# A change to a kernel

A Trainium2 kernel in raw Bass for eight cores. Each change is traced through the code before it is run; then its result is given, and at the end why.

## The kernel

This version passes the check below. Parts that the changes do not touch are left out, as marked.

~~~python
from contextlib import ExitStack
import numpy as np
import concourse.bass as bass
from concourse import mybir
F32 = mybir.dt.float32
F32R = mybir.dt.float32r
BF16 = mybir.dt.bfloat16
I32 = mybir.dt.int32
U32 = mybir.dt.uint32
ALU = mybir.AluOpType
ACT = mybir.ActivationFunctionType
AX = mybir.AxisListType
P = 128
B = 8
S = 256
D = 256
NT = S // P
NF = D // P
H = 16
DH = D // H
G = P // (2 * DH)
NE = 8
FE = 1024
# ... lines 24 to 28 left out
HALF = 64
FIRST, SECOND, GUARD, MASK_ROW, THIRD = 0, DH, 2 * DH, 2 * DH + 2, 3 * DH
# ... lines 31 to 34 left out
LB = P + P // LD
UNIT = 4 * NF * D
# ... lines 37 to 43 stand in the diff
ROWS = {"L0s": ["L0_xattn_sa_bv", "L0_xattn_sa_bo", "L0_xattn_ln1_g", "L0_xattn_ln1_b"],
        "L0c": ["L0_xattn_ca_bv", "L0_xattn_ca_bo", "L0_xattn_ln2_g", "L0_xattn_ln2_b"],
# ... lines 46 to 67 left out
for _n, _k in [(n, NF) for n in COLS] + [("L0_xattn_ffn_b1", 8), ("L3_xattn_ffn_b1", 8),
                                         ("experts", NE * FE // P), ("router_w", NF * NE), ("router_b", NE),
                                         ("iota", NE), ("key_ones", 1), ("query_ones", 1), ("even", 1), ("odd", 1), ("heads", 2 * 2 * G), ("ident", P),
                                         ("blocks", LB)]:
    COFF[_n] = _o
# ... lines 73 to 89 stand in the diff
    "L1c": dict(front=11, turned=3, queries=6, message=6, product=1),
    "L1df": dict(front=12, turned=3),
# ... lines 92 to 95 left out
def piece(x):
    return slice(x * PIECE, (x + 1) * PIECE)
class Mark:
    def __init__(self, sem, base):
        self.sem, self.base = sem, base
    def at(self, k):
        return self.sem, self.base + k
class Core:
    def __init__(self, nc, ctx, d):
        self.nc, self.ctx, self.d = nc, ctx, d
        sb = lambda n, s, t=F32: ctx.enter_context(nc.sbuf_tensor(n, s, t))
# ... lines 107 to 123 left out
        self.hi = [sb(f"w_hi{i}", [P, UNIT], F32R) for i in range(HI_SLOTS)]
        self.rows = [sb(f"rows{i}", [P, MAXROWS, D]) for i in range(ROW_SLOTS)]
        self.cols = sb("cols", [P, NCOLS])
        self.sel = sb("sel", [P, 4, G, P], F32R)
        self.ident = self.cols[:, COFF["ident"]:COFF["ident"] + P]
        self.ident_heads = self.ident.rearrange("p (g i x) -> p g i x", g=G, i=2)
        self.ident_bf = sb("ident_bf", [P, P], BF16)
        self.still = self.ident_bf[:, :].unsqueeze(1).broadcast_to([P, 2 * S // P, P])
        self.eps = sb("eps", [P, 1])
# ... lines 133 to 142 stand in the diff
        self.qh = sb("qh", [P, NF, S], F32R)
        self.ql = sb("ql", [P, NF, S], F32R)
        self.kh = sb("kh", [P, NF, S], F32R)
        self.kl = sb("kl", [P, NF, S], F32R)
        self.xh, self.xl = self.qh, self.ql
# ... lines 148 to 154 stand in the diff
        self.rcp_sums = sb("rcp_sums", [P, NF, NT, 2 * G])
        self.on = sb("on", [P, NF, S])
# ... lines 157 to 170 left out
        self.psum = ctx.enter_context(nc.psum_tensor("psum", [P, 8, 512], F32))
        self.unit_in = [self.mark(f"unit_in{i}", 0) for i in range(RING)]
        self.unit_done = {}
    def mark(self, name, k):
        if name not in self.sems:
            self.sems[name] = self.ctx.enter_context(self.nc.semaphore(name))
            self.counts[name] = 0
        m = Mark(self.sems[name], self.counts[name])
        self.counts[name] += k
        return m
    def keep_warm(self, pe, n, bank):
# ... lines 182 to 193 stand in the diff
        return self.psum[:, i, 0:S]
    def col(self, name, j=0):
        c = COFF[name] + j
        return self.cols[:, c:c + 1]
    def unit(self, name):
        return self.ring[UINDEX[name] % RING]
    def unit_ready(self, name):
        i = UINDEX[name]
        return self.unit_in[i % RING].sem, 16 * (i // RING + 1)
# ... lines 203 to 207 left out
class Turn:
    BANKS = 0, 2
    def __init__(self, c, src, ready, out, ln=None, by_tile=True, takes=1):
        self.c, self.src, self.ready, self.out, self.ln = c, src, ready, out, ln
        self.behind = [NT - 1 - t if by_tile else 0 for t in range(NT)]
        self.turned = c.mark("turned", NF)
        self.taken_a = c.mark("turn_taken_act", takes)
        self.taken_v = c.mark("turn_taken_dve", takes)
    def tensor(self, pe):
        c = self.c
        ready, last = self.ready
# ... lines 219 to 246 left out
    def __init__(self, c, src, ready, ln=None):
        super().__init__(c, src, ready, c.xT, ln, takes=1 if ln else 0)
        self.hi_a, self.hi_v = c.mark("turn_hi_act", 1 if ln else NF), c.mark("turn_hi_dve", 1 if ln else 0)
        self.lo = c.mark("turn_lo", NF)
# ... lines 251 to 301 left out
        self.c, self.src, self.from_ = c, src, ready
        self.r = Rstd(c)
        self.normed = c.mark("normed", NT)
        self.ready = self.normed.at(NT)
# ... lines 306 to 321 left out
class Finish:
    def __init__(self, c, kind, layer, state, state_ready, bias, g):
        self.c, self.kind, self.layer, self.state, self.from_, self.bias, self.g = c, kind, layer, state, state_ready, bias, g
# ... lines 325 to 327 left out
        self.ready = self.x_done.at(NT)
# ... lines 329 to 341 left out
    def vector(self, v):
# ... lines 343 to 350 left out
        src = out
        if self.kind == "post":
            src = [c.y[:, t, :] for t in range(NT)]
# ... lines 354 to 366 left out
        for t in range(NT):
            last = c.row(self.layer, self.g + 1) if self.kind == "post" else c.xb[:, t, :]
# ... lines 369 to 384 left out
class Attention:
    Q_BANK, K_BANK = (3, 0), (4, 5)
    SEL_K, SEL_Q = ((6, 7), (4, 5)), ((2, 3), (6, 7))
    ROW_BANKS, GUARD_BANK, COLUMN_BANK, PV_BANK = (0, 1, 2), 3, 4, 6
    LAST_BANK = 1
    BLOCKS = 2 * NF
    HALVES = 2
    UNITS = HALVES * NT
    def __init__(self, c, name, state_ready, bq, bk, kind, g, mask=None, ln=None, kvT=None, kv_ready=None, by_tile=True):
        self.c, self.name, self.bq, self.bk, self.mask = c, name, bq, bk, mask
        self.cross = kvT is not None
# ... lines 396 to 398 left out
        self.kvT, self.kv_ready = kvT if self.cross else c.xT, kv_ready
        n = self.BLOCKS
# ... lines 401 to 409 stand in the diff
        self.neg_rows, self.guards = mk("neg_rows", n), mk("guards", n)
# ... lines 411 to 418 stand in the diff
        self.ready = self.fin.ready
        c.unit_done[name] = self.fin.out_psum.at(NT)
        self.fill = None
# ... lines 422 to 427 stand in the diff
    def step(self, engine):
        if self.fill:
# ... lines 430 to 433 left out
    def q_proj(self, pe, f):
        project_features(self.c, pe, self.c.half(self.Q_BANK[f]), self.c.unit(self.name), 0, D, f, self.c.xT
                         ).then_inc(self.q_psum.sem, 1)
# ... lines 437 to 458 stand in the diff
        if mask is not None:
            part = mask[:, tile, :] if self.mask == "self" else mask[:, :]
            at = slice(0, S) if self.mask == "self" else slice(tile * P, (tile + 1) * P)
            m = pe.matmul(out[:, :, at], self.c.ident_bf[:, :], part.unsqueeze(1).broadcast_to([P, 2, at.stop - at.start]),
                          start=False, stop=True, skip_group_check=True)
# ... lines 464 to 470 stand in the diff
            pe.wait_ge(*self.maxed.at(n - rows + 1))
        elif n == 0:
# ... lines 473 to 493 stand in the diff
            for t in range(NT):
# ... lines 495 to 522 stand in the diff
            pe.wait_ge(*self.vx.at(2))
        if self.fill and b == self.BLOCKS // 2 and k == 0:
            pe.wait_ge(*self.fill_left)
        pe.wait_ge(*self.exps.at(self.UNITS * b + 2 * (k + 1)))
        for g in range(G):
            q = self.queries_of(k)
            m = pe.matmul(self.pv_psum(b, 2 * DH * g)[:, q], c.vx[:, k, f * G + g, i, :],
                          c.e[b % 2][:, k, g, q], start=k == 0, stop=k == NT - 1, tile_position=(0, 2 * DH * g),
                          skip_group_check=True)
        if k == NT - 1:
# ... lines 533 to 550 stand in the diff
        for t in range(NT):
            m = pe.matmul(self.sums_at(f)[:, t, i::2], c.pv_sb[:, f, i, t * P:(t + 1) * P], c.cols[:, a + i:a + 2 * G:2],
                          start=True, stop=True)
        if i:
            m.then_inc(self.sums_psum.sem, 1)
    def product(self, pe, f):
# ... lines 557 to 559 left out
        for t in range(NT):
            a = 3 * NF * D + f * D
            m = pe.matmul(c.half(2 * t), c.on[:, f, t * P:(t + 1) * P], w[:, a:a + D], start=f == 0, stop=f == NF - 1,
                          skip_group_check=True)
# ... lines 564 to 578 left out
    def tensor(self, pe):
# ... lines 580 to 599 left out
        c.keep_warm(pe, WARM[self.name]["split"], 2)
        if not self.cross:
# ... lines 602 to 625 stand in the diff
        c.keep_warm(pe, WARM[self.name]["rows2"], 5)
        self.score_rows(pe, 1, 1, 0)
        pe.wait_ge(*self.qx_a.at(NF))
# ... lines 629 to 633 left out
            self.step("tensor")
# ... lines 635 to 642 stand in the diff
            if b == 0 and not self.cross:
# ... lines 644 to 668 left out
                self.step("tensor")
# ... lines 670 to 685 stand in the diff
            self.next.context_keys(pe, 0)
# ... lines 687 to 691 left out
    def k_split(self, a, f):
        c = self.c
        a.wait_ge(*self.k_psum.at(f + 1))
        a.activation(c.kh[:, f, :], c.half(self.K_BANK[f]), ACT.Identity, bias=c.col(self.bk, f)).then_inc(self.k_hi.sem, 1)
    def q_split(self, a, f):
# ... lines 697 to 711 stand in the diff
            i = a.activation(c.qx[:, f, 0:n, :], self.stack_psum(self.SEL_Q[f][0], n), ACT.Copy)
        i.then_inc(self.qx_a.sem, 1)
    def stack_psum(self, bank, n):
        return self.c.psum[:, bank:bank + n // 2, :].rearrange("p a (g s) -> p (a g) s", s=S)
    def mine(self, f, all_tiles):
        return G if f or all_tiles else G // 2
    def scalar(self, a):
# ... lines 719 to 721 left out
        if self.norm:
# ... lines 723 to 740 stand in the diff
        for b in range(self.BLOCKS):
            if b >= 2:
                a.wait_ge(*self.pv.at(b - 1))
            for k in range(NT):
                for j in range(self.HALVES):
                    a.wait_ge(*self.keyed.at(self.UNITS * b + self.HALVES * k + j + 1))
                    bias = dict(bias=c.key_bias[:, k:k + 1]) if self.mask == "keys" else {}
# ... lines 748 to 755 left out
        if self.next:
# ... lines 757 to 765 stand in the diff
        a.activation(c.pv_sb[:, 1, 1, :], self.pv_psum(self.BLOCKS - 1), ACT.Copy).then_inc(self.weighted.sem, 1)
    def k_rest(self, v, f):
        c = self.c
        v.wait_ge(*self.k_hi.at(f + 1))
        v.scalar_tensor_tensor(c.kl[:, f, :], c.half(self.K_BANK[f]), c.col(self.bk, f), c.kh[:, f, :].bitcast(F32),
                               ALU.add, ALU.subtract).then_inc(self.k_lo.sem, 1)
    def q_rest(self, v, f):
        c = self.c
        v.wait_ge(*self.q_hi.at(f + 1))
        v.scalar_tensor_tensor(c.ql[:, f, :], c.half(self.Q_BANK[f]), c.col(self.bq, f), c.qh[:, f, :].bitcast(F32),
                               ALU.add, ALU.subtract).then_inc(self.q_lo.sem, 1)
    def spread_values(self, v):
# ... lines 778 to 780 left out
        src = c.bank(self.V_BANK).rearrange("p t (u x d) -> p t u x d", x=2, d=DH)
        bv = c.row(self.name, 0).rearrange("p (u x d) -> p u x d", x=2, d=DH)
        for x in range(2):
# ... lines 784 to 821 stand in the diff
        v.wait_ge(*self.sums_psum.at(f + 1))
        v.reciprocal(c.rcp_sums[:, f, :, :], self.sums_at(f)).then_inc(self.rcp.sem, 1)
        v.wait_ge(*self.rcp.at(f + 1))
        v.tensor_copy(c.rcp[:, f, :].rearrange("p (t h d) -> p t h d", t=NT, d=DH),
                      c.rcp_sums[:, f, :, :].unsqueeze(3).broadcast_to([P, NT, 2 * G, DH])).then_inc(self.rcp_spread.sem, 1)
# ... lines 827 to 841 stand in the diff
        self.multiply(v, 1)
    def vector(self, v):
# ... lines 844 to 849 left out
            self.norm.apply(v)
# ... lines 851 to 856 stand in the diff
                self.k_rest(v, f)
# ... lines 858 to 878 left out
        for _ in range(2):
# ... lines 880 to 899 left out
class FeedForward:
# ... lines 901 to 907 stand in the diff
        self.beside = None
        self.after = None
# ... lines 910 to 915 left out
        self.hi, self.lo = c.mark("hidden_hi", self.n), c.mark("hidden_lo", self.n)
        self.full_a, self.full_v = c.mark("hidden_act", self.n // 2), c.mark("hidden_dve", self.n // 2)
        self.fin = Finish(c, kind, name, state, state_ready, bias, g)
        self.ready = self.fin.ready
# ... lines 920 to 924 left out
    def split_ahead(self, pool, m):
        c = self.c
        w = c.unit(self.units[m])
        hi, lo = self.weights(m)
# ... lines 929 to 940 left out
    def tensor(self, pe):
# ... lines 942 to 950 left out
        for j in range(n):
# ... lines 952 to 954 left out
            columns = [slice(k * self.hidden + j * P, k * self.hidden + (j + 1) * P) for k in range(NF)]
# ... lines 956 to 1032 left out
        self.cross = context is not None
        mk = c.mark
# ... lines 1035 to 1045 left out
        self.ready = self.fin.ready
# ... lines 1047 to 1197 left out
        self.turned, self.taken = c.mark("normed_context_turned", 1), c.mark("normed_context_taken", NF)
        self.ready = self.taken.at(NF)
# ... lines 1200 to 1215 left out
class ContextLayers:
# ... lines 1217 to 1220 left out
        mk = lambda name, k: c.mark("context_" + name, k)
        self.psum, self.taken = mk("psum", self.STEPS), mk("taken", self.STEPS)
# ... lines 1223 to 1226 left out
        self.xb, self.scaled, self.done = mk("plus_bias", 2), mk("scaled", 2 * NT), mk("done", 2 * NT)
        self.ready = self.done.at(2 * NT)
        self.bank = c.bank(self.BANK)
# ... lines 1230 to 1354 left out
        for _ in range(4):
            yield
        v.wait_ge(*self.psum.at(5))
        psum = self.bank.rearrange("p a n -> p (a n)")[:, 0:NF * LB].rearrange("p (f n) -> p f n", f=NF)
# ... lines 1359 to 1395 left out
    def end(self, v, i):
# ... lines 1397 to 1410 left out
        for i, (out, mark) in enumerate(((self.kt, self.keys), (self.qT, self.queries))):
# ... lines 1412 to 1427 left out
class Experts:
    NB = FE // P // 2
    BANKS = (3, 4, 5, 1)
# ... lines 1431 to 1433 left out
    def __init__(self, c, state_ready, ln):
# ... lines 1435 to 1437 left out
        mk = c.mark
# ... lines 1439 to 1442 left out
        n = NE * self.NB
        self.hid_psum, self.gelu = mk("expert_hidden_psum", n), mk("gelu", 2 * n)
# ... lines 1445 to 1450 stand in the diff
        self.plan = {}
        counts = {}
        for e in range(NE):
            c.unit_done[f"E{e}1"], c.unit_done[f"E{e}2"] = self.hid_psum.at(self.NB * (e + 1)), self.out.at(e + 1)
            for m in range(2):
                ahead = e < self.AHEAD
                hi, lo = ("pool", "pool") if ahead else ("act", ("dve", "pool")[m])
# ... lines 1458 to 1468 left out
    def make_hi(self, eng, copy, e, m):
        c = self.c
        who, n, _, _ = self.plan[e, m]
        w, lo, hi = self.unit(e, m)
# ... lines 1473 to 1475 left out
    def make_lo(self, eng, e, m, at=slice(0, UNIT)):
        who_hi, n_hi, who, n = self.plan[e, m]
        w, lo, hi = self.unit(e, m)
# ... lines 1479 to 1481 left out
    def split_ahead(self, pool, e, m):
        who_hi, n_hi, who_lo, n_lo = self.plan[e, m]
        w, lo, hi = self.unit(e, m)
# ... lines 1485 to 1500 left out
        _, wl, wh = self.unit(e, 0)
# ... lines 1502 to 1513 left out
        _, wl, wh = self.unit(e, 1)
# ... lines 1515 to 1650 left out
    def gpsimd(self, pool):
        for e in range(self.AHEAD, NE):
            for m in range(2):
# ... lines 1654 to 1659 stand in the diff
    with ExitStack() as ctx:
        c = Core(nc, ctx, d)
        sb = lambda n, s, t=F32: ctx.enter_context(nc.sbuf_tensor(n, s, t))
# ... lines 1663 to 1687 left out
        set_up, mask_set, causal_set = c.mark("constants_set", 3), c.mark("masks_set", 5), c.mark("causal_set", 2)
# ... lines 1689 to 1695 stand in the diff
            if i >= RING:
                sp.wait_ge(*c.unit_done[UNITS[i - RING]])
            sp.dma_start(c.ring[i % RING][:, :], d["weights"][i]).then_inc(c.unit_in[i % RING].sem, 16)
        def load_rows(sp, i):
            name = RLAYERS[i]
            if i >= ROW_SLOTS:
                sp.wait_ge(*layers[RLAYERS[i - ROW_SLOTS]].ready)
            n = len(ROWS[name])
            sem = c.mark(f"rows_in{i % ROW_SLOTS}", 0).sem
            sp.dma_start(c.rows[i % ROW_SLOTS][:, 0:n, :],
                         d["rows"][ROFF[name]:ROFF[name] + n, :].partition_broadcast(P)).then_inc(sem, 16)
        class Start:
            def sync(self, sp):
                sp.dma_start(c.X[:, :, :], d["x"]).then_inc(x_in.sem, 16)
                half = UNIT // 2
                sp.dma_start(c.ring[0][:, 0:half], d["weights"][0][:, 0:half]).then_inc(first_in.sem, 16)
# ... lines 1712 to 1716 left out
            def scalar(self, a):
# ... lines 1718 to 1723 left out
                for which, row in KEY_PLACES:
                    a.activation(c.place(which, row), c.ident_heads, ACT.Copy).then_inc(sel_set[1].sem, 1)
# ... lines 1726 to 1732 left out
            def vector(self, v):
# ... lines 1734 to 1737 left out
                v.tensor_copy(c.ident_bf[:, :], c.ident).then_inc(set_up.sem, 1)
                v.wait_ge(*sel_zero.at(1))
                for which, row in QUERY_PLACES:
# ... lines 1741 to 1746 stand in the diff
                for vo in (c.vo, c.vo_ctx):
                    pool.memset(vo[:, :, :, P:LB], 1.0).then_inc(zeros.sem, 1)
# ... lines 1749 to 1751 left out
            def set_masks(self, v):
                v.wait_ge(*mask_in.at(64))
                for out, src in ((c.mask_q, mi[0]), (c.mask_k, mi[1])):
                    v.tensor_scalar(out[:, :, :], src[:, :, :], 0.0, MASKED, ALU.is_equal, ALU.mult).then_inc(mask_set.sem, 1)
                v.tensor_scalar(c.key_bias[:, :], kc, 0.0, MASKED * SCALE, ALU.is_equal, ALU.mult).then_inc(mask_set.sem, 1)
                v.tensor_scalar(c.key_row[:, 0:S], kr[:, 0:S], 0.0, None, ALU.is_equal).then_inc(mask_set.sem, 1)
                v.tensor_scalar(c.key_row[:, S:S + P], kr[:, S:S + P], 0.0, MASKED, ALU.is_equal, ALU.mult).then_inc(mask_set.sem, 1)
# ... lines 1759 to 1764 left out
            def take_context(self, a):
                a.wait_ge(*ctx_turned.at(1))
                a.activation(c.ctxT[:, :, :], c.bank(1), ACT.Copy).then_inc(ctx_taken.sem, 1)
            def double_context(self, pool):
                pool.wait_ge(*ctx_in.at(16))
                pool.tensor_tensor(c.C[:, :, :], c.ctx_in[:, :, :], c.ctx_in[:, :, :], ALU.add).then_inc(doubled.sem, 1)
                pool.wait_ge(*causal_in.at(32))
                for out, src in ((c.causal_q, causal[0]), (c.causal_k, causal[1])):
                    pool.tensor_copy(out[:, :], src).then_inc(causal_set.sem, 1)
# ... lines 1774 to 1776 left out
        def add(stage):
            stages.append(stage)
            return stage
        l0s = add(Attention(c, "L0s", x_in.at(16), "L0_xattn_sa_bq", "L0_xattn_sa_bk", "post", 2, mask="self", by_tile=False))
        ctxn = ContextNorm(c, ctx_taken.at(1))
        l0c = add(Attention(c, "L0c", l0s.ready, "L0_xattn_ca_bq", "L0_xattn_ca_bk", "post", 2, mask="keys",
                            kvT=c.ctxT, kv_ready=ctx_taken.at(1)))
# ... lines 1784 to 1790 stand in the diff
        l0s.fill_left, l0c.fill_left = context.taken.at(7), context.taken.at(context.STEPS - 1)
# ... lines 1792 to 1805 left out
        moe = add(Experts(c, l2c.ready, ln("L2_xattn_moe_ln")))
        l3s = add(Attention(c, "L3s", moe.ready, "L3_xattn_mmha_wq_b", "L3_xattn_mmha_wk_b", "pre", 0, mask="causal",
                            ln=ln("L3_xattn_ln1")))
# ... lines 1809 to 1814 stand in the diff
        l0s.ahead = [(l0f, 0), (l0f, 1)]
        l2s.ahead = [(moe, 0, 0), (moe, 0, 1)]
        l2c.ahead = [(moe, 1, 0), (moe, 1, 1)]
        l3s.ahead = [(l3f, 0), (l3f, 1)]
# ... lines 1819 to 1821 left out
        with nc.Block() as block:
            @block.sync
            def _(sp):
# ... lines 1825 to 1845 left out
            def _(pe):
# ... lines 1847 to 1852 left out
            def _(a):
# ... lines 1854 to 1857 left out
            def _(v):
# ... lines 1859 to 1862 left out
            def _(pool):
# ... lines 1864 to 1905 left out
    half = lambda rows: np.isin(np.arange(P) % HALF, rows).astype(np.float32).reshape(P, 1)
# ... lines 1907 to 1911 left out
    odd = (np.arange(P) // DH % 2).astype(np.float32).reshape(P, 1)
# ... lines 1913 to 1926 left out
        mask, keys = a["mask_Bx1xSxS2_if1"][b, 0], a["mask_Bx1x1xS2_if1"][b, 0, 0]
# ... lines 1928 to 1939 left out
~~~

## The check

Each version is built for the chip and then run in the instruction-level simulator with its race detector on. The run must end, and the outputs must be finite and agree with the reference within bounds. A version can fail by a data race, a semaphore race, a deadlock, NaN or inf, wrong values, a read of memory that it has not written, or a refusal by the build. The simulator fills memory that was never written with NaN and refuses most reads of bytes that still belong to an earlier tile.

## Change 1, to the kernel above

~~~diff
--- before.py
+++ after.py
@@ -37,7 +37,7 @@
 UNITS = ["L0s", "L0c", "L0f1", "L0f2", "L1e", "L1ef", "L1s", "L1c", "L1df", "L2s", "L2c"] + \
         [f"E{e}{m}" for e in range(NE) for m in "12"] + ["L3s", "L3c", "L3f1", "L3f2"]
 UINDEX = {n: i for i, n in enumerate(UNITS)}
-RING = 7
+RING = 6
 HI_SLOTS = 4
 PIECES = 8
 PIECE = UNIT // PIECES
@@ -73,17 +73,17 @@
     _o += _k
 NCOLS = _o
 WARM = {
-    "L0s": dict(front=0, turned=14, split=1, evac=6, guards=4, rows2=1, rows3=0, loop_start=0, columns=0, block=0, loop=0, end=3,
+    "L0s": dict(front=0, turned=14, split=1, evac=2, guards=4, rows2=1, rows3=0, loop_start=0, columns=0, loop=0, weighted=2,
                 sums=3, spread=3, product=3),
-    "L0c": dict(front=8, turned=3, split=2, evac=5, guards=5, rows2=2, rows3=0, loop_start=0, columns=1, block=2, loop=0, end=3,
+    "L0c": dict(front=8, turned=3, split=2, evac=1, guards=4, rows2=2, rows3=0, loop_start=0, columns=0, loop=0, weighted=2,
                 sums=3, spread=4, product=3),
-    "L2s": dict(front=24, turned=3, split=1, evac=5, guards=2, rows2=0, rows3=1, loop_start=2, columns=0, block=2, loop=2, end=3,
+    "L2s": dict(front=24, turned=3, split=1, evac=1, guards=2, rows2=1, rows3=1, loop_start=0, columns=0, loop=1, weighted=2,
                 sums=3, spread=3, product=3),
-    "L2c": dict(front=4, turned=3, split=2, evac=5, guards=6, rows2=2, rows3=0, loop_start=3, columns=0, block=2, loop=2, end=3,
-                sums=3, spread=4, product=4),
-    "L3s": dict(front=14, turned=3, split=1, evac=5, guards=2, rows2=1, rows3=0, loop_start=2, columns=0, block=2, loop=2, end=3,
+    "L2c": dict(front=4, turned=3, split=2, evac=1, guards=3, rows2=1, rows3=1, loop_start=0, columns=0, loop=1, weighted=2,
+                sums=3, spread=4, product=3),
+    "L3s": dict(front=14, turned=3, split=1, evac=1, guards=2, rows2=1, rows3=1, loop_start=0, columns=0, loop=1, weighted=2,
                 sums=3, spread=3, product=3),
-    "L3c": dict(front=4, turned=3, split=2, evac=5, guards=6, rows2=1, rows3=2, loop_start=3, columns=0, block=2, loop=2, end=3,
+    "L3c": dict(front=4, turned=3, split=2, evac=1, guards=3, rows2=1, rows3=1, loop_start=0, columns=0, loop=1, weighted=2,
                 sums=3, spread=4, product=3),
     "L0f": dict(front=14, turned=3),
     "L1s": dict(front=3, turned=2, queries=2, message=6, product=1),
@@ -133,10 +133,10 @@
         self.exps, self.big = two_kinds("exps_sb", [P, 4 * UNIT])
         tile = lambda i: self.big[:, i * UNIT:(i + 1) * UNIT]
         self.qx = tile(0).rearrange("p (f g s) -> p f g s", f=NF, g=G)
-        self.kx = tile(1).rearrange("p (f g s) -> p f g s", f=NF, g=G)
+        self.kx = [x.rearrange("p (f g s) -> p f g s", f=NF, g=G) for x in (tile(1), sb("kx_odd", [P, UNIT], F32R)[:, :])]
         self.e = [self.exps[:, (2 + i) * UNIT:(3 + i) * UNIT].rearrange("p (k g s) -> p k g s", k=NT, g=G) for i in range(2)]
         self.tile = lambda i: tile(i).rearrange("p (f s) -> p f s", s=S)
-        self.hid_hi = [self.tile(i) for i in range(2)]
+        self.hid_hi = [self.tile(1 - i) for i in range(2)]
         self.hid_lo = [self.tile(2 + i) for i in range(2)]
         self.hid_l0 = self.exps[:, 2 * UNIT:3 * UNIT].rearrange("p (f s) -> p f s", s=S)
         self.hid = sb("hid", [P, FE // P, S])
@@ -148,7 +148,6 @@
         self.vx = sb("vx", [P, NT, NF * G, 2, 2 * DH])
         self.pv_sb = sb("pv_sb", [P, NF, 2, S])
         self.picked = sb("picked", [P, NF, S])
-        self.picked_odd = sb("picked_odd", [P, S])
         self.neg = [sb(f"neg{i}", [P, NT, G]) for i in range(2)]
         self.negb = [sb(f"negb{i}", [P, NT, G, 3], BF16) for i in range(2)]
         self.rcp = sb("rcp", [P, NF, S])
@@ -182,12 +181,11 @@
         for _ in range(n):
             pe.matmul(self.psum[:, bank, :], self.ident_bf[:, :], self.still,
                       start=True, stop=True)
+    def other_half(self, i):
+        h = slice(HALF * (1 - i), HALF * (2 - i))
+        return self.kx[i][h, :, :, :].rearrange("p f g s -> p (f g s)").bitcast(F32)
     def place(self, which, row):
         return self.sel[:, which, :, :].rearrange("p g (i n) -> p g i n", i=2)[:, :, :, row:row + DH]
-    def hum(self, pe, n):
-        for _ in range(n):
-            pe.matmul(self.psum[0:2 * DH, Attention.GUARD_BANK, :], self.ident_bf[:, 0:2 * DH],
-                      self.still, start=True, stop=True, tile_position=(0, 0))
     def bank(self, i, a=2):
         return self.psum[:, i, :].rearrange("p (a n) -> p a n", a=a)
     def half(self, i):
@@ -401,9 +399,11 @@
         mk = c.mark
         self.q_psum, self.k_psum, self.v_psum = mk("q_psum", NF), mk("k_psum", NF), mk("v_psum", 1)
         self.q_hi, self.q_lo, self.k_hi, self.k_lo = mk("q_hi", NF), mk("q_lo", NF), mk("k_hi", NF), mk("k_lo", NF)
-        self.q_sel, self.k_sel = mk("q_stacked", NF), mk("k_stacked", NF)
+        self.q_sel, self.k_sel = mk("q_stacked", NF * G // 2), mk("k_stacked", NF * G // 2)
         self.qx_a, self.qx_v = mk("qx_act", NF), mk("qx_dve", 1)
-        self.kx_a, self.kx_v = mk("kx_act", NF), mk("kx_dve", 0 if self.cross else 1)
+        self.kx_a, self.kx_v = mk("kx_act", 3 if self.cross else 4), mk("kx_dve", 1)
+        self.kx_at = {(0, 0): (1, 0), (0, 1): (1, 1), (1, 0): (2, 1), (1, 1): (3, 1)} if self.cross else \
+                     {(0, 0): (1, 1), (0, 1): (2, 1), (1, 0): (3, 1), (1, 1): (4, 1)}
         self.vx = mk("values", 2)
         self.scores, self.maxed = mk("scores", self.UNITS * n), mk("maxed", self.UNITS * n)
         self.neg_hi, self.neg_lo = mk("neg_hi", n), mk("neg_lo", n)
@@ -411,8 +411,8 @@
         self.keyed, self.exps = mk("keyed_scores", self.UNITS * n), mk("exps", self.UNITS * n)
         self.pv, self.weighted, self.sums_psum = mk("pv", n), mk("weighted", 1), mk("sums_psum", NF)
         self.weighted_even = mk("weighted_even", 1)
-        self.weighted_first = mk("weighted_first", 1)
-        self.picked = mk("picked", 4)
+        self.weighted_odd = mk("weighted_odd", 1)
+        self.picked = mk("picked", 1 + NF)
         self.rcp, self.on = mk("reciprocal", NF), mk("normalised", NF)
         self.rcp_spread, self.rcp_psum = mk("reciprocal_spread", NF), mk("reciprocal_psum", NF)
         self.fin = Finish(c, kind, name, c.X, state_ready, 1, g)
@@ -422,6 +422,7 @@
         self.start = None
         self.next = None
         self.ahead = []
+        self.zeros = None
         self.masks = {"self": (c.mask_q, c.mask_k), "causal": (c.causal_q, c.causal_k)}.get(mask)
     def queries_of(self, k):
         return slice(k * P if self.mask == "causal" else 0, S)
@@ -437,22 +438,31 @@
     def v_proj(self, pe):
         project_tokens(self.c, pe, self.c.bank(self.V_BANK), self.c.unit(self.name), 2 * NF * D, self.kvT
                        ).then_inc(self.v_psum.sem, 1)
-    def stack(self, pe, banks, which, hi, lo, f, mask=None):
-        c = self.c
+    def block(self, b):
+        return b % NF, b // NF
+    def keys_there(self, pe, f, i):
+        a, v = self.kx_at[f, i]
+        pe.wait_ge(*self.kx_a.at(a))
+        pe.wait_ge(*self.kx_v.at(v))
+    def stack(self, pe, banks, which, hi, lo, f, lo_ready, done, mask=None):
+        c = self.c
+        out = lambda g: c.psum[:, banks[g // 2], (g % 2) * S:(g % 2 + 1) * S]
         for g in range(G):
-            out = c.psum[:, banks[g // 2], (g % 2) * S:(g % 2 + 1) * S]
-            pe.matmul(out, c.sel[:, which, g, :], hi[:, f, :], start=True, stop=False)
-            m = pe.matmul(out, c.sel[:, which + 1, g, :], lo[:, f, :], start=False, stop=mask is None)
+            pe.matmul(out(g), c.sel[:, which, g, :], hi[:, f, :], start=g % 2 == 0, stop=False, skip_group_check=True)
+        pe.wait_ge(*lo_ready)
+        for g in range(G):
+            m = pe.matmul(out(g), c.sel[:, which + 1, g, :], lo[:, f, :], start=False, stop=mask is None, skip_group_check=True)
             if mask is not None:
-                m = pe.matmul(out, mask[:, S:S + P], mask[:, 0:S], start=False, stop=True)
-        return m
+                m = pe.matmul(out(g), mask[:, S:S + P], mask[:, 0:S], start=False, stop=True, skip_group_check=True)
+            if g % 2:
+                m.then_inc(done.sem, 1)
     def stack_k(self, pe, f):
-        pe.wait_ge(*self.k_lo.at(NF if f else 1))
+        pe.wait_ge(*self.k_hi.at(NF if f else 1))
         mask = self.c.key_row[0:1, :] if self.mask == "keys" else None
-        self.stack(pe, self.SEL_K[f], 2, self.c.kh, self.c.kl, f, mask).then_inc(self.k_sel.sem, 1)
+        self.stack(pe, self.SEL_K[f], 2, self.c.kh, self.c.kl, f, self.k_lo.at(NF if f else 1), self.k_sel, mask)
     def stack_q(self, pe, f):
-        pe.wait_ge(*self.q_lo.at(f + 1))
-        self.stack(pe, self.SEL_Q[f], 0, self.c.qh, self.c.ql, f).then_inc(self.q_sel.sem, 1)
+        pe.wait_ge(*self.q_hi.at(f + 1))
+        self.stack(pe, self.SEL_Q[f], 0, self.c.qh, self.c.ql, f, self.q_lo.at(f + 1), self.q_sel)
     def scores_of(self, pe, out, lhs, rhs, mask, tile, seen):
         for x in range(2):
             m = pe.matmul(out[:, x, seen], lhs(x), rhs(x)[:, seen], start=x == 0, stop=mask is None, skip_group_check=True)
@@ -464,7 +474,7 @@
         return m
     def score_rows(self, pe, b, t, j):
         c = self.c
-        f, i = divmod(b, 2)
+        f, i = self.block(b)
         n = self.UNITS * b + self.HALVES * t + j
         rows = len(self.ROW_BANKS)
         if n >= rows:
@@ -473,21 +483,22 @@
             pe.wait_ge(*self.q_lo.at(NF))
             if self.cross:
                 pe.wait_ge(*self.vx.at(2))
-        if i == 0 and t == 0 and j == 0:
-            pe.wait_ge(*self.qx_a.at(f + 1))
-            pe.wait_ge(*self.kx_a.at(f + 1))
-            if f == 0:
-                pe.wait_ge(*self.qx_v.at(1))
-                pe.wait_ge(*self.kx_v.at(0 if self.cross else 1))
-        h = slice(HALF * i, HALF * (i + 1))
+            if self.zeros:
+                pe.wait_ge(*self.zeros)
+        if t == 0 and j == 0:
+            if i == 0:
+                pe.wait_ge(*self.qx_a.at(f + 1))
+                if f == 0:
+                    pe.wait_ge(*self.qx_v.at(1))
+            self.keys_there(pe, f, i)
         out = c.bank(self.ROW_BANKS[n % rows])
         mask = self.masks[0] if self.masks else None
         seen = slice(0, (t + 1) * P if self.mask == "causal" else S)
-        self.scores_of(pe, out, lambda x: c.qx[h, f, 2 * j + x, t * P:(t + 1) * P], lambda x: c.kx[h, f, 2 * j + x, :], mask, t, seen
+        self.scores_of(pe, out, lambda x: c.qx[:, f, 2 * j + x, t * P:(t + 1) * P], lambda x: c.kx[i][:, f, 2 * j + x, :], mask, t, seen
                        ).then_inc(self.scores.sem, 1)
     def guard_rows(self, pe, b):
         c = self.c
-        r = HALF * (b % 2) + GUARD
+        r = self.guard_row(b)
         pe.wait_ge(*self.guards.at(b))
         pe.wait_ge(*self.neg_lo.at(b + 1))
         for g in range(G):
@@ -495,28 +506,29 @@
                 m = pe.transpose(self.guard_psum(b)[:, g, t * P:(t + 1) * P], c.negb[b % 2][:, t, g, :], c.ident_bf[:, :],
                                  tile_position=(0, r))
         m.then_inc(self.neg_rows.sem, 1)
+    def guard_row(self, b):
+        return HALF * self.block(b)[1] + GUARD
     def guard_psum(self, b):
-        r = HALF * (b % 2) + GUARD
+        r = self.guard_row(b)
         return self.c.psum[r:r + 3, self.GUARD_BANK, :].bitcast(BF16).rearrange("p (g s) -> p g s", s=S)
     def score_columns(self, pe, b, k):
         c = self.c
-        f, i = divmod(b, 2)
-        h = slice(HALF * i, HALF * (i + 1))
+        f, i = self.block(b)
         mask = self.masks[1] if self.masks else None
         if k == 0:
             pe.wait_ge(*self.guards.at(b + 1))
         for j in range(self.HALVES):
             x = self.UNITS * b + self.HALVES * k + j
             if x < self.HALVES:
-                pe.wait_ge(*self.kx_a.at(NF))
+                self.keys_there(pe, 1, 1)
             else:
                 pe.wait_ge(*self.exps.at(x - 1))
             c.keep_warm(pe, WARM[self.name]["columns"], self.COLUMN_BANK + j)
-            self.scores_of(pe, c.bank(self.COLUMN_BANK + j), lambda x: c.kx[h, f, 2 * j + x, k * P:(k + 1) * P],
-                           lambda x: c.qx[h, f, 2 * j + x, :], mask, k, self.queries_of(k)).then_inc(self.keyed.sem, 1)
+            self.scores_of(pe, c.bank(self.COLUMN_BANK + j), lambda x: c.kx[i][:, f, 2 * j + x, k * P:(k + 1) * P],
+                           lambda x: c.qx[:, f, 2 * j + x, :], mask, k, self.queries_of(k)).then_inc(self.keyed.sem, 1)
     def values(self, pe, b, k):
         c = self.c
-        f, i = divmod(b, 2)
+        f, i = self.block(b)
         if b == 0 and k == 0:
             pe.wait_ge(*self.qx_a.at(NF))
         if b == 0 and not self.cross:
@@ -533,18 +545,19 @@
             m.then_inc(self.pv.sem, 1)
     def pv_psum(self, b, row=None):
         rows = slice(0, P) if row is None else slice(row, row + 2 * DH)
-        f, i = divmod(b, 2)
+        f, i = self.block(b)
         if b == self.BLOCKS - 1:
             return self.c.psum[rows, self.LAST_BANK, 0:S]
-        return self.c.psum[rows, self.PV_BANK + f, i * S:(i + 1) * S]
+        return self.c.psum[rows, self.PV_BANK + i, f * S:(f + 1) * S]
     def sums(self, pe, f, i):
         c = self.c
-        if f == 0:
-            pe.wait_ge(*self.weighted_first.at(1))
+        if f == 0 and i == 0:
+            pe.wait_ge(*self.weighted_even.at(1))
+            pe.wait_ge(*self.picked.at(1))
+        elif f == 0:
+            pe.wait_ge(*self.weighted_odd.at(1))
+        elif i == 0:
             pe.wait_ge(*self.picked.at(2))
-        elif i == 0:
-            pe.wait_ge(*self.weighted_even.at(1))
-            pe.wait_ge(*self.picked.at(3))
         else:
             pe.wait_ge(*self.weighted.at(1))
         a = COFF["heads"] + i * 2 * G
@@ -602,24 +615,23 @@
             self.stack_k(pe, 0)
         self.stack_q(pe, 0)
         if self.cross:
+            self.keys_there(pe, 0, 1)
+            self.stack_q(pe, 1)
             pe.wait_ge(*self.vx.at(2))
-        c.keep_warm(pe, WARM[self.name]["evac"], 1 if self.cross else 4)
+        else:
+            self.stack_k(pe, 1)
+        c.keep_warm(pe, WARM[self.name]["evac"], 1)
         if self.start:
             for mark in self.start.ready:
                 pe.wait_ge(*mark)
         for n in range(len(self.ROW_BANKS)):
             self.score_rows(pe, 0, *divmod(n, self.HALVES))
         if not self.cross:
-            self.stack_k(pe, 1)
-        pe.wait_ge(*self.kx_a.at(1))
-        pe.wait_ge(*self.kx_v.at(0 if self.cross else 1))
-        if self.cross:
+            self.keys_there(pe, 0, 1)
             self.stack_q(pe, 1)
         self.score_rows(pe, 0, 1, 1)
-        if not self.cross:
-            self.stack_q(pe, 1)
         self.score_rows(pe, 1, 0, 0)
-        pe.wait_ge(*self.kx_a.at(NF))
+        self.keys_there(pe, 1, 1)
         c.keep_warm(pe, WARM[self.name]["guards"], 5)
         self.guard_rows(pe, 0)
         self.score_rows(pe, 1, 0, 1)
@@ -635,8 +647,6 @@
         c.keep_warm(pe, WARM[self.name]["loop_start"], 5)
         for b in range(self.BLOCKS - 1):
             ahead = b + 2 < self.BLOCKS
-            if b:
-                c.hum(pe, WARM[self.name]["block"])
             self.score_columns(pe, b, 0)
             if ahead:
                 self.score_rows(pe, b + 2, 0, 0)
@@ -670,16 +680,16 @@
         last = self.BLOCKS - 1
         self.score_columns(pe, last, 0)
         self.values(pe, last - 1, 0)
-        for i in range(2):
-            self.sums(pe, 0, i)
         self.values(pe, last - 1, 1)
-        c.hum(pe, WARM[self.name]["end"])
         self.score_columns(pe, last, 1)
+        self.sums(pe, 0, 0)
+        self.sums(pe, 0, 1)
+        self.values(pe, last, 0)
+        c.keep_warm(pe, WARM[self.name]["weighted"], 5)
+        self.sums(pe, 1, 0)
         self.spread_reciprocals(pe, 0)
-        self.values(pe, last, 0)
-        self.sums(pe, 1, 0)
+        self.values(pe, last, 1)
         self.product(pe, 0)
-        self.values(pe, last, 1)
         c.keep_warm(pe, WARM[self.name]["sums"], 5)
         self.sums(pe, 1, 1)
         if self.next:
@@ -697,15 +707,25 @@
         c = self.c
         a.wait_ge(*self.q_psum.at(f + 1))
         a.activation(c.qh[:, f, :], c.half(self.Q_BANK[f]), ACT.Identity, bias=c.col(self.bq, f)).then_inc(self.q_hi.sem, 1)
-    def k_stacked(self, a, f):
-        c = self.c
-        a.wait_ge(*self.k_sel.at(f + 1))
+    def k_stacked(self, a, f, i):
+        c = self.c
         n = self.mine(f, self.cross)
-        a.activation(c.kx[:, f, 0:n, :], self.stack_psum(self.SEL_K[f][0], n), ACT.Identity, bias=c.col("key_ones")).then_inc(self.kx_a.sem, 1)
+        a.wait_ge(*self.k_sel.at(2 * f + n // 2))
+        h = self.half(i)
+        a.activation(c.kx[i][h, f, 0:n, :], self.stack_psum(self.SEL_K[f][0], n)[h], ACT.Identity, bias=c.col("key_ones")[h]
+                     ).then_inc(self.kx_a.sem, 1)
+    def k_second(self, a):
+        c = self.c
+        h = self.half(1)
+        a.wait_ge(*self.k_sel.at(2))
+        a.activation(c.kx[1][h, 0, :, :], self.stack_psum(self.SEL_K[0][0], G)[h], ACT.Identity, bias=c.col("key_ones")[h]
+                     ).then_inc(self.kx_a.sem, 1)
+    def half(self, i):
+        return slice(HALF * i, HALF * (i + 1))
     def q_stacked(self, a, f):
         c = self.c
-        a.wait_ge(*self.q_sel.at(f + 1))
         n = self.mine(f, False)
+        a.wait_ge(*self.q_sel.at(2 * f + n // 2))
         if self.mask == "keys":
             i = a.activation(c.qx[:, f, 0:n, :], self.stack_psum(self.SEL_Q[f][0], n), ACT.Identity, bias=c.col("query_ones"))
         else:
@@ -723,18 +743,21 @@
             self.norm.scalar(a)
         self.turn.scalar(a)
         if self.cross:
-            self.k_stacked(a, 0)
+            self.k_stacked(a, 0, 0)
         for f in range(NF):
             self.q_split(a, f)
             if not self.cross:
                 self.k_split(a, f)
         if not self.cross:
-            self.k_stacked(a, 0)
+            self.k_stacked(a, 0, 0)
         self.q_stacked(a, 0)
+        if not self.cross:
+            self.k_second(a)
         if self.start:
             self.start.take_context(a)
-        self.k_stacked(a, 1)
+        self.k_stacked(a, 1, 0)
         self.q_stacked(a, 1)
+        self.k_stacked(a, 1, 1)
         self.take_guards(a, 0)
         for _ in range(2):
             self.step("scalar")
@@ -757,9 +780,9 @@
             self.next.k_split(a, 0)
         self.fin.scalar(a)
     def take_guards(self, a, b):
-        r = HALF * (b % 2) + GUARD
+        r = self.guard_row(b)
         a.wait_ge(*self.neg_rows.at(b + 1))
-        a.activation(self.c.qx[r:r + 3, b // 2, :, :], self.guard_psum(b), ACT.Copy).then_inc(self.guards.sem, 1)
+        a.activation(self.c.qx[r:r + 3, self.block(b)[0], :, :], self.guard_psum(b), ACT.Copy).then_inc(self.guards.sem, 1)
     def take_weighted(self, a):
         c = self.c
         a.wait_ge(*self.pv.at(self.BLOCKS))
@@ -784,38 +807,44 @@
             v.tensor_tensor(c.vx[:, :, :, x, x * DH:(x + 1) * DH], src[:, :, :, x, :],
                             bv[:, :, x, :].unsqueeze(1).broadcast_to([P, NT, H // 2, DH]), ALU.add
                             ).then_inc(self.vx.sem, 1)
+    def keys_second(self, v):
+        c = self.c
+        h = self.half(1)
+        v.wait_ge(*self.k_sel.at(2))
+        v.tensor_scalar(c.kx[1][h, 0, :, :], self.stack_psum(self.SEL_K[0][0], G)[h], c.col("key_ones")[h], None, ALU.add
+                        ).then_inc(self.kx_v.sem, 1)
     def stacked(self, v):
         c = self.c
         if not self.cross:
-            v.wait_ge(*self.k_sel.at(1))
-            v.tensor_scalar(c.kx[:, 0, 2:4, :], c.bank(self.SEL_K[0][1]), c.col("key_ones"), None, ALU.add).then_inc(self.kx_v.sem, 1)
-        v.wait_ge(*self.q_sel.at(1))
+            h = self.half(0)
+            v.wait_ge(*self.k_sel.at(2))
+            v.tensor_scalar(c.kx[0][h, 0, 2:4, :], c.bank(self.SEL_K[0][1])[h], c.col("key_ones")[h], None, ALU.add
+                            ).then_inc(self.kx_v.sem, 1)
+        v.wait_ge(*self.q_sel.at(2))
         if self.mask == "keys":
             i = v.tensor_scalar(c.qx[:, 0, 2:4, :], c.bank(self.SEL_Q[0][1]), c.col("query_ones"), None, ALU.add)
         else:
             i = v.tensor_copy(c.qx[:, 0, 2:4, :], c.bank(self.SEL_Q[0][1]))
         i.then_inc(self.qx_v.sem, 1)
-    def take_first(self, v):
-        c = self.c
-        v.wait_ge(*self.pv.at(2))
-        v.tensor_copy(c.pv_sb[:, 0, :, :], c.bank(self.PV_BANK)).then_inc(self.weighted_first.sem, 1)
     def take_even(self, v):
         c = self.c
+        v.wait_ge(*self.pv.at(NF))
+        v.tensor_copy(c.pv_sb[:, :, 0, :], c.bank(self.PV_BANK)).then_inc(self.weighted_even.sem, 1)
+    def pick_even(self, v):
+        c = self.c
+        v.tensor_scalar(c.picked[:, :, :], c.bank(self.PV_BANK), c.col("even"), None, ALU.mult).then_inc(self.picked.sem, 1)
+    def take_odd(self, v):
+        c = self.c
         v.wait_ge(*self.pv.at(self.BLOCKS - 1))
-        v.tensor_copy(c.pv_sb[:, 1, 0, :], self.pv_psum(self.BLOCKS - 2)).then_inc(self.weighted_even.sem, 1)
-    def pick_even(self, v, f):
-        c = self.c
-        v.wait_ge(*self.pv.at(2 * f + 1))
-        v.wait_ge(*self.picked.at(2 * f))
-        v.tensor_scalar(c.picked_odd[:, :], self.pv_psum(2 * f), c.col("even"), None, ALU.mult).then_inc(self.picked.sem, 1)
+        v.tensor_copy(c.pv_sb[:, 0, 1, :], self.pv_psum(self.BLOCKS - 2)).then_inc(self.weighted_odd.sem, 1)
     def pick_odd(self, v, f):
         c = self.c
-        v.wait_ge(*self.pv.at(2 * f + 2))
-        v.wait_ge(*self.picked.at(2 * f + 1))
         if f:
             v.wait_ge(*self.weighted.at(1))
-        src = c.pv_sb[:, f, 1, :] if f else self.pv_psum(1)
-        v.scalar_tensor_tensor(c.picked[:, f, :], src, c.col("odd"), c.picked_odd[:, :], ALU.mult, ALU.add
+        else:
+            v.wait_ge(*self.picked.at(1))
+        src = c.pv_sb[:, f, 1, :] if f else self.pv_psum(self.BLOCKS - 2)
+        v.scalar_tensor_tensor(c.picked[:, f, :], src, c.col("odd"), c.picked[:, f, :], ALU.mult, ALU.add
                                ).then_inc(self.picked.sem, 1)
     def reciprocals(self, v, f):
         c = self.c
@@ -827,15 +856,14 @@
     def multiply(self, v, f):
         c = self.c
         v.wait_ge(*self.rcp_psum.at(f + 1))
-        v.wait_ge(*self.picked.at(2 * f + 2))
+        v.wait_ge(*self.picked.at(f + 2))
         v.tensor_tensor(c.on[:, f, :], c.picked[:, f, :], c.psum[:, self.PV_BANK + f, S:2 * S], ALU.mult).then_inc(self.on.sem, 1)
     def normalise(self, v):
-        self.take_first(v)
-        self.pick_even(v, 0)
+        self.take_even(v)
+        self.pick_even(v)
+        self.take_odd(v)
         self.pick_odd(v, 0)
         self.reciprocals(v, 0)
-        self.take_even(v)
-        self.pick_even(v, 1)
         self.multiply(v, 0)
         self.reciprocals(v, 1)
         self.pick_odd(v, 1)
@@ -851,6 +879,7 @@
         self.turn.vector(v)
         if self.cross:
             self.spread_values(v)
+            self.keys_second(v)
         for f in range(NF):
             self.q_rest(v, f)
             if not self.cross:
@@ -901,7 +930,7 @@
     BANKS = (1, 3, 4, 5, 6, 7)
     def __init__(self, c, name, units, hi_slots, hidden, state, state_ready, b1, kind, bias, g, ln=None, full=None):
         self.full = c.hid if full is None else full
-        self.hid_hi, self.hid_lo = c.tile(0), c.tile(1)
+        self.hid_hi, self.hid_lo = c.tile(0), c.tile(3)
         self.banks = len(self.BANKS)
         self.place_left = None
         self.fill = None
@@ -1445,6 +1474,7 @@
         self.hid_hi, self.hid_lo = mk("expert_hidden_hi", n), mk("expert_hidden_lo", n)
         self.out, self.last_first = mk("expert_out_psum", NE), mk("last_expert_first_tile", 1)
         self.mixed = mk("mixed", NT * (NE + 1))
+        self.zeros = mk("keys_zero_again", PIECES)
         self.ready = self.mixed.at(NT * (NE + 1))
         self.hi_done = [{who: mk(f"w{m + 1}_hi_{who}", 0) for who in ("act", "pool")} for m in range(2)]
         self.lo_done = [{who: mk(f"w{m + 1}_lo_{who}", 0) for who in ("dve", "pool")} for m in range(2)]
@@ -1654,6 +1684,10 @@
                 if self.plan[e, m][2] == "pool":
                     for x in range(PIECES):
                         self.make_lo(pool, e, m, piece(x))
+        pool.wait_ge(*self.out.at(NE - 1))
+        for x in range(PIECES):
+            pool.memset(self.c.other_half(0)[:, piece(x)], 0.0).then_inc(self.zeros.sem, 1)
+        pool.wait_ge(*self.zeros.at(PIECES))
     def sync(self, sp):
         pass
 def program(nc, d):
@@ -1689,7 +1723,7 @@
         sel_set = [c.mark(f"{n}_selection_set", 3) for n in ("query", "key")]
         sel_zero = c.mark("selections_zero", 1)
         ctx_turned, ctx_taken = c.mark("given_context_turned", 1), c.mark("given_context_taken", 1)
-        zeros = c.mark("zeros_set", 5)
+        zeros = c.mark("zeros_set", 7)
         doubled = c.mark("context_doubled", 1)
         layers = {}
         def load_unit(sp, i):
@@ -1741,6 +1775,10 @@
                     v.tensor_copy(c.place(which, row), c.ident_heads).then_inc(sel_set[0].sem, 1)
             def gpsimd(self, pool):
                 pool.memset(c.sel[:, :, :, :].bitcast(F32), 0.0).then_inc(sel_zero.sem, 1)
+                pool.wait_ge(*sel_zero.at(1))
+                for i in range(2):
+                    pool.memset(c.other_half(i), 0.0).then_inc(zeros.sem, 1)
+                    pool.wait_ge(*zeros.at(i + 1))
                 pool.memset(c.vx[:, :, :, :, :], 1.0).then_inc(zeros.sem, 1)
                 for i in range(2):
                     pool.memset(c.negb[i][:, :, :, :], 0.0).then_inc(zeros.sem, 1)
@@ -1784,7 +1822,7 @@
         l0s.next, l0s.start = l0c, start
         start.first_ready = first_in.at(16)
         start.selected = [m.at(3) for m in sel_set]
-        start.ready = (mask_set.at(5), zeros.at(5), ctx_taken.at(1))
+        start.ready = (mask_set.at(5), zeros.at(7), ctx_taken.at(1))
         context = ContextLayers(c, doubled.at(1))
         l0f = add(FeedForward(c, "L0f", ("L0f1", "L0f2"), (0, 1), 1024, c.X, l0c.ready, "L0_xattn_ffn_b1", "post", 0, 1, full=c.hid_l0))
         fill = dict.fromkeys(("tensor", "scalar", "vector", "gpsimd"))
@@ -1809,6 +1847,7 @@
         l3c = add(Attention(c, "L3c", l3s.ready, "L3_xattn_mha_wq_b", "L3_xattn_mha_wk_b", "pre", 0,
                             ln=ln("L3_xattn_ln2"), kvT=c.ctxT, kv_ready=ctx_taken.at(1)))
         l3s.next = l3c
+        l3s.zeros = moe.zeros.at(PIECES)
         l3f = add(FeedForward(c, "L3f", ("L3f1", "L3f2"), (0, 1), 1024, c.X, l3c.ready, "L3_xattn_ffn_b1", "pre", 0, 0,
                               ln=ln("L3_xattn_ln3")))
         stored = c.mark("stored", 16 * NT)
~~~

### Trace

1. The diff in order.
 - `RING` 7→6.
 - `WARM`: new counts; `block` and `end` go, `weighted` comes.
 - `kx` becomes a pair, `tile(1)` and the new `kx_odd`. `hid_hi` is swapped; `picked_odd` goes.
 - `other_half` added, `hum` removed.
 - Marks: `q_sel`/`k_sel` count 4, `kx_a` counts 3 or 4, `kx_v` counts 1, `kx_at` added, `picked` counts 3.
 - `block(b)` becomes `(b % 2, b // 2)`.
 - `stack` runs all hi matmuls, then waits for lo, then runs the lo matmuls. `stack_k`/`stack_q` first wait on `k_hi`/`q_hi`.
 - Scores contract 128 rows.
 - `pv_psum` and `sums` are re-indexed.
 - `tensor()` is reordered at its start and end.
 - ACT gets `k_stacked(f, i)` and `k_second`; DVE gets `keys_second`, `take_odd` and a new `normalise`.
 - `FeedForward.hid_lo` moves to tile 3.
 - Experts re-zero half of `kx[0]`; the start adds two memsets, so `zeros` counts 7.

2. Space. UNIT = 4·2·256 = 2048 fp32 = 8 KiB. `kx_odd` costs 8 KiB, one ring slot less returns 8 KiB, and `picked_odd` returns 1 KiB. The total shrinks.

3. Stacking counts. G = 128/32 = 4. `if g % 2` increments at g = 1 and 3, two per f, so the total is 4, as marked. ACT waits `2 * f + n // 2`: for f=0, n=2 that is 1 (the first bank); for f=1, n=4 it is 4. `k_second` and `stacked` wait for 2. These agree.

4. `kx_at`. Without cross, the ACT order is (0,0), `k_second`, (1,0), (1,1), giving values 1, 2, 3, 4, as in the table. With cross it is (0,0), (1,0), (1,1), giving 1, 2, 3, with (0,1) on `kx_v`. This matches.

5. Is each half of `kx` that contributes nothing written before use? The start memsets `other_half(0)`, rows 64–127 of `kx[0]`, and `other_half(1)`, rows 0–63 of `kx[1]`. `start.ready` includes `zeros.at(7)`: 2 + 1 for `vx` + 2 for `negb` + 2 for `vo`. PE waits for it before the first `score_rows`. The experts overwrite `tile(1)`; Pool waits `out.at(NE - 1)`, then clears 8 pieces, and L3s waits `zeros.at(PIECES)` at n == 0. Which expert last uses tile 1 stands in omitted lines; the swap suggests e = 6, but this is not shown.

6. Do the wider reads of `qx` meet the guard writes? Blocks 0 and 2 share f = 0. `score_rows(2, …)` follows `score_columns(0, 0)`, which waits `guards.at(1)`, so rows 32–34 are written by then. Blocks 1 and 3 do the same with `guards.at(2)`. That ordering holds for the writes of blocks 0 and 1.

7. Who still reads the PSUM banks that `stack` now writes earlier? The constants are `Q_BANK, K_BANK = (3, 0), (4, 5)`, `SEL_K = ((6, 7), (4, 5))` and `SEL_Q = ((2, 3), (6, 7))`. In `stack_k(pe, 1)` the targets are banks 4 and 5, which also hold the key projections. DVE reads those in `k_rest`: `c.half(self.K_BANK[f])`, followed by `.then_inc(self.k_lo.sem, 1)`. The old code waited for `k_lo.at(NF)` before any matmul. The new one does `pe.wait_ge(*self.k_hi.at(NF if f else 1))`, issues four hi matmuls, and only then `pe.wait_ge(*lo_ready)`.

8. Trace for L0s, which is not cross.
 - PE runs `stack_k(0)`: `k_hi` ≥ 1, hi into 6 and 7, `k_lo` ≥ 1, lo.
 - PE runs `stack_q(0)`: `q_hi` ≥ 1, hi into 2 and 3, `q_lo` ≥ 1. Bank 3 was read by `q_rest(0)`, which stands before `k_rest(0)` on DVE, and `k_lo` ≥ 1 has already been met. That part closes.
 - PE runs `stack_k(1)`: `k_hi` ≥ 2. g=0 and g=1 write bank 4, whose reader `k_rest(0)` is done. g=2 with `start=True` writes bank 5, columns 0:256.
 - DVE's `k_rest(1)` reads bank 5, columns 0:256, and also waits for `k_hi` ≥ 2. Its increment is `k_lo` = 2, which PE awaits only after g=3.

9. Could another wait cover it? On DVE the order is `q_rest(0)`, `k_rest(0)`, `q_rest(1)`, `k_rest(1)`. The last DVE tick that PE has seen is `k_lo` = 1 or `q_lo` = 1, both earlier than `k_rest(1)`. The ACT tick `k_hi` = 2 releases both engines at once. `keep_warm` is not a wait. Nothing orders the PE write of bank 5 against the DVE read. The Trainium skill's page on PSUM says that a TensorE write and a VectorE access on one bank and quadrant at once raise a collision; here the very bytes are shared too.

10. The same form in cross: `stack_q(0)` waits for `q_hi` ≥ 1 and then writes bank 3, while `q_rest(0)` reads `half(3)`. No `stack_k(0)` stands in front there. Three omitted lines of the constructor could alter the banks for cross, so this one is only likely.

11. The end of `tensor()`. `score_columns(last, 1)` puts its j=1 scores in `COLUMN_BANK + 1` = bank 5, for the exp that takes `exps` to 16. Next come `sums(0, ·)`, then `values(last, 0)`, which waits for `exps.at(12 + 2)` = 14, then `keep_warm(…["weighted"], 5)` with 2 matmuls using `start=True` on bank 5. Does any wait require `exps` = 16 by then? `weighted_even`, `weighted_odd` and `picked.at(1)` concern pv of blocks 0–2, and 14 is below 16. ACT may still be reading bank 5, or may not have begun. Previously the bank-5 `keep_warm` came after `values(last, 1)`, which waits for 16. This is a second unordered pair, with wrong exponentials possible.

12. `RING` = 6: unit 6 waits for L0s, unit 7 for L0c. Which units the context fill uses stands in omitted lines, and nothing printed shows a cycle. In `normalise`, `picked` runs 1, 2, 3, which matches `multiply` at f + 2.

13. Weighing. The earliest fault is in L0s: PE overwrites bank 5 while `k_rest(1)` may read it, with both released by `k_hi` = 2. The detector should report that before any output is compared. The bank-5 warm-up near the end of each attention is a further race of the same class. No refusal by the build and no deadlock is visible in the printed lines. The forecast is a data race on a PSUM bank.

Verdict before the run: it fails with a data race (chance of passing: 4 in 100).

### Result

The version failed with a data race.

~~~text
PsumBankConflict: PSUM bank conflict (core 0): PE WRITE(psum) and the earlier DVE READ(psum) both use PSUM bank 5, partitions 0-31, and nothing orders them: the earlier instruction is DVE instruction #12 and engine PE is only synchronized with DVE instructions through #10.
Prior Instruction I-4445 : DVE TensorScalarPtr wait:S[k_hi]>=2 out=[dt.float32r@kl_set+256:[[512, 128], [1, 256]]] in=[dt.float32@psum_set+2560:[[4096, 128], [1, 256]], dt.float32@cols_set+3:[[444, 128], [1, 1]], dt.float32@kh_set+256:[[512, 128], [1, 256]]] op0=AluOpType.add reverse0=False op1=AluOpType.subtract reverse1=False apply_transpose=False is_tensor_scalar_addr=False is_scalar_tensor_tensor=True is_tensor_tensor_scan=False negate_second_output=False  update:S[k_lo]++1
Current Instruction I-220 :  PE Matmult out=[dt.float32@psum_set+2560:[[4096, 128], [1, 256]]] in=[dt.float32r@kh_set+256:[[512, 128], [1, 256]], dt.float32r@sel_set+1280:[[2048, 128], [1, 128]]] start_tensor_calc=True stop_tensor_calc=False tile_size=(128, 128) tile_position=(0, 0) 
~~~

## Trying a fix

Steps 7 to 9 found this fault. PE `I-220` is the hi matmul of `stack_k(pe, 1)` into bank 5; DVE `I-4445`, #12, is `k_rest(1)`, reading that bank. Both need only `k_hi` at 2, and PE knows DVE through #10. Where target and projection banks meet, the lo mark must come first.

~~~diff
--- before.py
+++ after.py
@@ -458,9 +458,11 @@
                 m.then_inc(done.sem, 1)
     def stack_k(self, pe, f):
-        pe.wait_ge(*self.k_hi.at(NF if f else 1))
+        first = self.k_lo if set(self.SEL_K[f]) & set(self.K_BANK) else self.k_hi
+        pe.wait_ge(*first.at(NF if f else 1))
         mask = self.c.key_row[0:1, :] if self.mask == "keys" else None
         self.stack(pe, self.SEL_K[f], 2, self.c.kh, self.c.kl, f, self.k_lo.at(NF if f else 1), self.k_sel, mask)
     def stack_q(self, pe, f):
-        pe.wait_ge(*self.q_hi.at(f + 1))
+        first = self.q_lo if set(self.SEL_Q[f]) & set(self.Q_BANK) else self.q_hi
+        pe.wait_ge(*first.at(f + 1))
         self.stack(pe, self.SEL_Q[f], 0, self.c.qh, self.c.ql, f, self.q_lo.at(f + 1), self.q_sel)
     def scores_of(self, pe, out, lhs, rhs, mask, tile, seen):
@@ -621,8 +623,8 @@
         else:
             self.stack_k(pe, 1)
-        c.keep_warm(pe, WARM[self.name]["evac"], 1)
         if self.start:
             for mark in self.start.ready:
                 pe.wait_ge(*mark)
+        c.keep_warm(pe, WARM[self.name]["evac"], 1)
         for n in range(len(self.ROW_BANKS)):
             self.score_rows(pe, 0, *divmod(n, self.HALVES))
@@ -686,5 +688,5 @@
         self.sums(pe, 0, 1)
         self.values(pe, last, 0)
-        c.keep_warm(pe, WARM[self.name]["weighted"], 5)
+        c.keep_warm(pe, WARM[self.name]["weighted"], self.GUARD_BANK)
         self.sums(pe, 1, 0)
         self.spread_reciprocals(pe, 0)
~~~

The lo wait orders `k_rest(1)` before bank 5 is rewritten, and likewise `q_rest(0)` for bank 3; disjoint banks keep the early hi matmuls. Two further hazards go: the `evac` warm-up overwrote bank 1 before `take_context` had read it, and the `weighted` warm-up overwrote bank 5 before `exps` reached 16. The guard bank is free after `guards.at(4)`. No count changes. Left-out readers, such as those of `sums_at`, or a hidden hazard around the wider `qx` reads remain the main risk. Chance of passing: 77 in 100.

The patched version failed with a data race.

~~~text
RaceCondition: Serialization hazard (Pool instruction with Q7 core 4 writing SBUF partitions 64-79 then Pool instruction with Q7 core 0 writing SBUF partitions 64-79): the earlier instruction is Pool instruction #195 and engine Pool is only synchronized with Pool instructions through #187 when the current instruction issues; two Q7 cores both reading, or both writing, the same 16 SBUF partitions at the same time can corrupt data and hang the Pool engine (seen on trn2 hardware). Make the Pool engine wait for the earlier instruction's completion before it issues the current one.
Earlier instruction:
I-6018 :  PL TensorTensor wait:S[unit_in2]>=80 out=[dt.float32r@w2_r_set+1792:[[2048, 128], [1, 256]]] in=[dt.float32@w2_set+1792:[[2048, 128], [1, 256]], dt.float32@w_hi3_set+1792:[[2048, 128], [1, 256]]] op=AluOpType.subtract  update:S[w2_lo_pool]++1
Current instruction:
[cut]
~~~

### A second try, on top of the first

The first fault is gone; another that it hid now shows. The earlier instruction is `I-6018`, Pool #195, a `make_lo` subtract over 128 partitions; Pool has seen its own work only through #187. The current instruction is cut, but core 0 on partitions 64-79 fits the change's `pool.memset` of `other_half(0)`, whose operand starts at partition 64, where `I-6018` uses core 4. `out.at(NE - 1)` covers experts 0 to 6; the gap of eight equals the `PIECES` subtracts of the last expert's second unit. The repair has to wait for those too. `out.at(NE)` marks that unit as used, as `unit_done` shows, and so likely follows all its lo pieces on PE. A direct wait on `w2_lo_pool` would do, but its counts stand in left-out lines. Widening the memset to start at partition 0 would instead race with `k_stacked`.

~~~diff
--- before.py
+++ after.py
@@ -1687,5 +1687,5 @@
                     for x in range(PIECES):
                         self.make_lo(pool, e, m, piece(x))
-        pool.wait_ge(*self.out.at(NE - 1))
+        pool.wait_ge(*self.out.at(NE))
         for x in range(PIECES):
             pool.memset(self.c.other_half(0)[:, piece(x)], 0.0).then_inc(self.zeros.sem, 1)
~~~

The mark `out` counts `NE`, so the wait can be met, and no expert needs `zeros`, so no cycle arises. It carries Pool past #195 through PE, as the old wait carried it to #187. The start's two `other_half` memsets already wait one by one, and the closing `zeros.at(PIECES)` protects later Pool work. What remains is that the run stopped before the last two attentions, where a hidden race or a left-out line could still show. Chance of passing: 85 in 100.

The patched version passed the check.

The pass bears out that `out.at(NE)` puts Pool past `I-6018`; no run tested the `q_lo` choice or the two warm-up moves alone, and nothing ran on a chip. The patch cures both reported faults but adds order: clearing now follows the last expert's output mark, where its subtracts, beside the old `out.at(NE - 1)`, would do; `stack_k` at f=1 also holds back bank 4, as before the change, and in cross `stack_q` at f=0 also holds back bank 2 if the left-out lines keep the printed banks. That mark's place and the `sums_at` bank were guesses at left-out lines.

## Why change 1 failed

The kernel before the change was protected by `pe.wait_ge(*self.k_lo.at(NF if f else 1))`, which stood before any matmul of `stack_k`. A bank that holds a projection may take the stacked operands only after both readers of it, the ACT split and the DVE rest, are done, and the hi mark speaks for ACT alone.

The rule comes from the message and from the Trainium skill's page on PSUM: two engines in one bank × quadrant at once collide, with wrong data for the reader. A chip could be harmed whenever the two overlap, the more so as the bytes are the same. Not run on a chip.

The second fault has its own rule, from its message and the Trainium skill's page on the GPSIMD engine: Pool's program order does not hold its Q7 cores against each other. Cores are counted from the operand's start partition, so Pool instructions that start at different partitions and both read, or both write, a shared block of 16 need a completion wait or an explicit drain. Before the change Pool had no such clearing after the experts.

The trace in hindsight. The forecast was right for the first run. Steps 7 to 9 decided it, naming bank 5 and `k_rest(1)`, as the message does. One reason in step 10 is false: in cross a `stack_k(0)` does stand in front of `stack_q(0)`, since ACT runs `k_stacked(a, 0, 0)`, which waits for `k_sel`, before `q_split` raises `q_hi`. The `k_lo` ≥ 1 of that `stack_k(0)` comes before `q_hi` ≥ 1 and so before `q_rest(0)`, so it orders nothing there. The conclusion of step 10 is still likely, as it depends on left-out constructor lines, and no message names that pair.

Step 8's account of bank 3 rests on `k_lo` ≥ 1 following `q_rest(0)`, and the DVE order that step 9 gives supports it.

Step 11's bank-5 warm-up was named by no message; the patched version moves it to `self.GUARD_BANK`. The trace did not examine the `evac` warm-up, which in the failing version writes bank 1 in L0s before PE waits for `ctx_taken`, although `take_context` reads `c.bank(1)`. The patched version puts it behind `start.ready`.

Step 5 followed the clearing of `kx[0]` as a question of data, and left open which expert last uses tile 1. It did not ask whether Pool's own last subtracts were done when the clearing began, and that is what the second run reported. The current instruction is cut from that message, so that it is the clearing is inferred from the core numbers and from the pass after the wait in front of it was moved.

To carry over. When a wait is moved from before a group of matmuls to its middle, list every PSUM bank the early matmuls write, and check that each bank's last reader is ordered by a wait that still stands in front. When a Pool instruction is added at another start partition, check that Pool has waited for its own earlier instructions on those partitions.
